# A change to a kernel

A Trainium2 kernel in raw Bass. Each change is traced through the code before it is run; then its result is given, and at the end why.

## The inputs

From the reference program:

~~~python
kernel_name = 'mk_xattn_ffn_d2_seqx_r4_27d458'
~~~

The reference program's inputs, by name, type and shape:

~~~text
x: float32 [8, 256, 256]
ctx_768: float32 [8, 256, 192]
L0_xattn_Wq: float32 [256, 512]
L0_xattn_Wk: float32 [192, 512]
L0_xattn_Wv: float32 [192, 512]
L0_xattn_Wo: float32 [512, 256]
L0_xattn_bo: float32 [256]
L0_ffn_ln1_w: float32 [256]
L0_ffn_ln1_b: float32 [256]
L0_ffn_w_qkv: float32 [256, 768]
L0_ffn_w_proj: float32 [256, 256]
L0_ffn_ln2_w: float32 [256]
L0_ffn_ln2_b: float32 [256]
L0_ffn_gate_w: float32 [256, 8]
L0_ffn_gate_b: float32 [8]
L0_ffn_w1: float32 [8, 256, 1024]
L0_ffn_w2: float32 [8, 1024, 256]
L1_xattn_Wq: float32 [256, 256]
L1_xattn_bq: float32 [256]
L1_xattn_Wk: float32 [192, 256]
L1_xattn_bk: float32 [256]
L1_xattn_Wv: float32 [192, 256]
L1_xattn_bv: float32 [256]
L1_ffn_router_W: float32 [256, 15]
L1_ffn_router_b: float32 [15]
L1_ffn_sW1: float32 [256, 256]
L1_ffn_sb1: float32 [256]
L1_ffn_sW2: float32 [256, 256]
L1_ffn_sb2: float32 [256]
L1_ffn_eW1: float32 [15, 256, 256]
L1_ffn_eb1: float32 [15, 256]
L1_ffn_eW2: float32 [15, 256, 256]
L1_ffn_eb2: float32 [15, 256]
~~~

## The kernel

This version passes the check below. Parts that the changes do not touch are left out, as marked.

~~~python
from contextlib import ExitStack
import concourse.bass as bass
from concourse import mybir
F32 = mybir.dt.float32
BF16 = mybir.dt.bfloat16
F16 = mybir.dt.float16
I32 = mybir.dt.int32
ALU = mybir.AluOpType
ACT = mybir.ActivationFunctionType
AX = mybir.AxisListType.X
P = 128
B, S, D = 8, 256, 256
NT = B * S // P
QT = S // P
KD = D // P
CP, KC = 96, 2
# ... lines 17 to 21 left out
E1, HID1, TOP1 = 15, 256, 3
# ... lines 23 to 29 left out
        self.eng, self.sem, self.base, self.k = eng, sem, base, 0
# ... lines 31 to 35 left out
def ge(eng, sem, value):
    if not isinstance(value, int) or value > 0:
        eng.wait_ge(sem, value)
class Carve:
    def __init__(self, region, words):
        self.region, self.words, self.at = region, words, 0
    def take(self, parts, *shape, dt=F32):
        n = 1
        for s in shape:
            n *= s
        w = n if dt in (F32, I32) else (n + 1) // 2
        v = self.region[0:parts, self.at:self.at + w]
        self.at += (w + 7) // 8 * 8
        assert self.at <= self.words, (self.at, self.words)
        if dt != F32:
            v = v.bitcast(dt)
        names = "abcd"[:len(shape)]
        if len(shape) > 1:
            v = v.rearrange("p (" + " ".join(names) + ") -> p " + " ".join(names), **dict(zip(names, shape)))
        return v
def tile2(t, b):
    return t[:, bass.ds(b * (QT * D), QT * D)]
def tile1(t, b, q):
    return t[:, bass.ds(b * (QT * D) + q * D, D)]
def layernorm(dve, ch, src, dst, ln, nth, done=None):
# ... lines 61 to 68 left out
    dve.tensor_scalar(var, mv[:, :, 1], EPS, None, ALU.add).then_inc(ln["var_ready"], 1)
    dve.wait_ge(ln["rstd_ready"], nth + 1)
    for q in range(QT):
        ins = dve.tensor_scalar(dst(q), src(q), mv[:, q, 0:1], rstd[:, q:q + 1], ALU.subtract, ALU.mult)
# ... lines 73 to 77 left out
def ln_stats(dve, ln, src, nth):
    for q in range(QT):
        dve.bn_stats(ln["stats"][:, q, :], src(q)).then_inc(ln["own"], 1)
def ln_variance(dve, ln, nth):
    dve.wait_ge(ln["own"], nth * 4 + 2)
    dve.memset(ln["spare"], 0.0)
    for q in range(QT):
        dve.bn_aggr(ln["mv"][:, q, :], ln["stats"][:, q, :]).then_inc(ln["own"], 1)
    dve.wait_ge(ln["own"], nth * 4 + 4)
    dve.tensor_scalar(ln["var"], ln["mv"][:, :, 1], EPS, None, ALU.add).then_inc(ln["var_ready"], 1)
# ... lines 88 to 90 left out
        ins = dve.tensor_scalar(dst(q), src(q), ln["mv"][:, q, 0:1], ln["rstd"][:, q:q + 1], ALU.subtract, ALU.mult)
    return ins
def ln_buffers(m, cv, tag):
    return dict(stats=cv.take(P, QT, 6), mv=cv.take(P, QT, 2), var=cv.take(P, QT), rstd=cv.take(P, QT),
                var_ready=m["sem"](tag + "var_ready"), rstd_ready=m["sem"](tag + "rstd_ready"), power=m["power"][:, :], spare=cv.take(P, 1), own=m["sem"](tag + "ln_own"))
# ... lines 96 to 98 left out
def build(nc, a, out):
    ctx = ExitStack()
    with ctx:
        def sb(name, shape, dt=F32):
            return ctx.enter_context(nc.sbuf_tensor(name, shape, dt))
        def sem(name):
            return ctx.enter_context(nc.semaphore(name))
# ... lines 106 to 110 left out
        W1WORDS = E0 * KD * HID0
        m["w1"] = sb("w1_all", [P, W1WORDS])
        m["w2"] = sb("w2_all", [P, W1WORDS])
        RW = 11000
        m["r"] = sb("r_all", [P, RW])
        m["RW"], m["W1WORDS"] = RW, W1WORDS
        m["ident"] = sb("ident", [P, P])
# ... lines 118 to 122 left out
        m["slots"] = sb("slots", [P, TOP1, NT], I32)
        m["owner"] = sb("owner", [P, 64], I32)
        m["top_p"] = sb("top_p", [P, TOP1, NT])
        m["cw"] = sb("cw", [P, NT, E1 + 1])
        m["psum"] = [ctx.enter_context(nc.psum_tensor(f"bank{i}", [P, 512], F32)) for i in range(8)]
        m["q_parts"] = nc.dram_tensor("q_parts", [2, 3, DH1, H1 // 2, 2 * S], BF16, kind="Internal").ap()
        m["k_parts"] = nc.dram_tensor("k_parts", [2, 6, DH1, H1 // 2, 2 * S], BF16, kind="Internal").ap()
        m["zs0"] = scratch("zs0", [TILES0 * P, D])
# ... lines 131 to 144 stand in the diff
        join1(nc, a, m, out)
def cross0(nc, a, m):
    cv, cr = Carve(m["w2"], m["W1WORDS"]), self0_weights(m)["carve"]
    n, W, FT = H0, DH0 + 1, H0 * DH0 // P
    wq, wo, bo = cv.take(P, KD, n * DH0), cv.take(P, FT, D), cv.take(P, D)
    wk, wv, ctxT = cv.take(CP, KC, n * DH0), cv.take(CP, KC, n * DH0), cv.take(CP, 2, KC, S)
# ... lines 151 to 153 left out
    pT = cr.take(P, 2, QT * S)
    p1 = pT.rearrange("p s n -> p (s n)").bitcast(BF16).rearrange("p (s k n two) -> p s k n two", s=2, k=QT, two=2)
    p2 = cr.take(P, 2, QT * S, dt=F16)
    v1, v2 = cr.take(P, 2, QT * n, W, dt=BF16), cr.take(P, 2, QT * n, W, dt=F16)
    nmax, rec, spare = cr.take(P, 2, QT), cr.take(P, 2, QT * 2), cr.take(P, 1)
# ... lines 159 to 167 stand in the diff
    NF, NTL = 7, 3
    def transposes(pe, bank, src):
        for k in range(2):
            for q in range(QT):
                ins = pe.transpose(bank[:, k * S + q * P:k * S + (q + 1) * P], src(k, q), ident[:, :])
# ... lines 173 to 209 left out
    def pe_side(pe, s, b, par, front, tail):
        f, t = b + 1, b - 1
        cx = ctxT[:, 1 - par]
        if front and s == 0:
            ge(pe, ctx_in[1 - par], 16 * ((f - (1 - par)) // 2) + 16 if isinstance(f, int) else 8 * (f - (1 - par)) + 16)
            ge(pe, f_act, NF * f)
            project(pe, f_ps[0], wk, KC, 0, cx).then_inc(f_job, 1)
        if front and s == 1:
            project(pe, f_ps[1], wk, KC, 2, cx).then_inc(f_job, 1)
# ... lines 219 to 229 left out
        if front and s in (6, 7):
            ge(pe, f_act, NF * f + 5)
            ge(pe, f_dve, 2 * f + 2)
            project(pe, f_ps[7 - s], wq, KD, 2 * (s - 6), xnT).then_inc(f_job, 1)
        if tail and s in (0, 2):
            ge(pe, att_done, (n // 2) * t + 2 + s)
            ge(pe, t_dve, NTL * t + s // 2)
            transposes(pe, t_ps, lambda k, q: att[:, q, (s + k) * P:(s + k + 1) * P]).then_inc(t_job, 1)
        if tail and s in (4, 5):
# ... lines 239 to 244 left out
            if s == 5:
                ins.then_inc(t_job, 1)
# ... lines 247 to 259 left out
    def act_E(act, b, h):
        ge(act, max_done, n * b + h + 1)
        ge(act, pt_full, n * b + h - 1)
        for q in range(QT):
            ins = act.activation(p[:, h % 2, q, :], s_ps[h % 2][:, q * S:(q + 1) * S], ACT.Exp,
                                 bias=nmax[:, h % 2, q:q + 1])
# ... lines 266 to 319 left out
    def dve_side(dve, s, b, par, front, tail):
# ... lines 321 to 324 left out
        if front and s == 1:
            ge(dve, f_job, NF * f - 2)
            ln_apply(dve, ln, lambda q: tile1(x, f, q), lambda q: xn[:, q, :], f).then_inc(xn_ready, 1)
        if front and s in (3, 4):
            i = s - 3
            ge(dve, f_act, NF * f + s)
            dve.tensor_tensor(v2[:, 1 - par, i * n:(i + 1) * n, 0:DH0], f_ps[i][:, :].rearrange("p (h w) -> p h w", h=n),
                              v1[:, 1 - par, i * n:(i + 1) * n, 0:DH0], ALU.subtract).then_inc(f_dve, 1)
        if tail and s in (1, 3):
            ge(dve, t_job, NTL * t + 1 + s // 2)
            dve.tensor_scalar(flat(attT[:, s - 1:s + 1, :]), t_ps[:, :], 1.0, None, ALU.mult).then_inc(t_dve, 1)
        if tail and s == 6:
            ge(dve, t_job, NTL * t + 3)
            ge(dve, bo_added, t + 1)
            dve.tensor_tensor(tile2(x, t), t_ps[:, :], tile2(x, t), ALU.add).then_inc(t_dve, 1)
# ... lines 340 to 352 left out
    def pool_turn(pool, b, par, front, heads, tail):
        if front:
            ln_power(pool, ln, b + 1)
            ge(pool, xn_ready, b + 2)
            pool.tensor_tensor(tile2(x, b + 1).rearrange("p (q d) -> p q d", q=QT),
                               tile2(x, b + 1).rearrange("p (q d) -> p q d", q=QT),
                               bo.unsqueeze(1).to_broadcast([P, QT, D]), ALU.add).then_inc(bo_added, 1)
    def turns(eng, turn):
# ... lines 361 to 364 left out
        with eng.Fori(1, B // 2 - 1) as i:
            turn(eng, i * 2 + 1, 1, True, True, True)
            turn(eng, i * 2 + 2, 0, True, True, True)
        turn(eng, B - 1, 1, False, True, True)
        turn(eng, B, 0, False, False, True)
# ... lines 370 to 383 stand in the diff
            wself = self0_weights(m)
            for name in ("wq", "wk", "wv", "wp", "ln1", "ln2", "ln2w", "ln2b", "gw", "gb"):
                src = a["s_" + name]
                if name in ("ln2w", "ln2b", "gb"):
                    src = src.partition_broadcast(P)
                sp.dma_start(wself[name], src).then_inc(m["w_self_in"], 16)
            w1v = m["w1"][:, :].rearrange("p (e n) -> p e n", e=E0)
            for b in range(B):
                if b + 2 < B:
                    sp.wait_ge(f_job, NF * b + 4)
                    sp.dma_start(ctxT[:, b % 2], a["ctxT"][b + 2]).then_inc(ctx_in[b % 2], 16)
                sp.dma_start(w1v[:, b, :], a["w1"][b]).then_inc(m["w1_in"], 16)
        @block.gpsimd
        def _(pool):
            pool.memset(v1.rearrange("p a g w -> p (a g) w")[:, :, DH0:W], 1.0).then_inc(start, 1)
            pool.memset(v2.rearrange("p a g w -> p (a g) w")[:, :, DH0:W], 0.0).then_inc(start, 1)
            pool.memset(m["power"][:, :], -0.5).then_inc(start, 1)
            pool.memset(m["cw"][:, :, :], 1.0).then_inc(start, 1)
            pool.memset(m["z"][:, :], 0.0).then_inc(start, 1)
            pool.wait_ge(start, 5)
            for name, tiles in (("zs0", TILES0), ("zs1", TILES1)):
                for t in range(0, tiles, NT):
                    k = min(NT, tiles - t)
# ... lines 407 to 420 stand in the diff
        def _(act):
            turns(act, act_turn)
        @block.vector
        def _(dve):
            dve.wait_ge(x_in, 16)
            turns(dve, dve_turn)
def self0_weights(m):
    cv = Carve(m["r"], m["RW"])
# ... lines 429 to 433 left out
def self0(nc, a, m):
    w = self0_weights(m)
    cv, cw = w["carve"], Carve(m["w2"], m["W1WORDS"])
    cw.at = m["W1WORDS"] // 2
# ... lines 438 to 440 left out
    pT = cv.take(P, 4, QT * S)
# ... lines 442 to 453 left out
    sem = m["sem"]
    ln = [ln_buffers(m, cv, f"s0_ln{i}_") for i in range(3)]
    (s_full, max_done, exp_done, pt_full, pt_ev, p2_dve, p2_pool, o_done, att_done, rec_ready, ones_set,
     f_job, f_act, f_dve, f_pool, t_job, t_act, t_dve, y0_ready, xn_ready, n2_ready, x_added, t_pool) = (
        sem("s0_" + s) for s in (
# ... lines 459 to 461 left out
    q_out, k_out = sem("s0_q_out"), sem("s0_k_out")
    half_in = [sem(f"s0_half_in{i}") for i in range(2)]
    qD, kD = m["q_parts"], m["k_parts"]
    s_ps, pt_ps, o_ps, f_ps, t_ps = m["psum"][0:2], m["psum"][2:4], m["psum"][4:6], m["psum"][6], m["psum"][7]
    x, z, ident = m["x"], m["z"], m["ident"]
# ... lines 467 to 578 left out
    def act_E(act, b, h):
        ge(act, max_done, n * b + h + 1)
        ge(act, pt_full, n * b + h - 1)
        for q in range(QT):
            ins = act.activation(p[:, h % 2, q, :], s_ps[h % 2][:, q * S:(q + 1) * S], ACT.Exp,
                                 bias=nmax[:, h % 2, q:q + 1])
# ... lines 585 to 589 left out
    def act_side(act, s, b, par, front, tail):
        f, t = b + 1, b - 1
        if front and s == 5:
            ge(act, f_job, 4 * f + 1)
            for k in range(KD):
                ins = act.activation(zT[:, k, :], f_ps[:, k * S:(k + 1) * S], ACT.Identity,
                                     bias=w["ln1"][:, 1, k:k + 1], scale=w["ln1"][:, 0, k:k + 1])
# ... lines 597 to 612 left out
        if tail and s == 13:
            ge(act, t_job, 4 * t + 3)
            for k in range(KD):
                ins = act.activation(z2T[:, k, :], t_ps[:, k * S:(k + 1) * S], ACT.Identity,
                                     bias=w["ln2"][:, 1, k:k + 1], scale=w["ln2"][:, 0, k:k + 1])
# ... lines 618 to 769 left out
    with nc.Block() as block:
        @block.sync
        def _(sp):
            w2v = m["w2"][:, :].rearrange("p (e n) -> p e n", e=E0)
            for e in range(E0 // 2):
                sp.dma_start(w2v[:, e, :], a["w2"][e]).then_inc(m["w2_in"], 16)
            sp_front(sp, 0, 0)
            sp_front(sp, 1, 1)
            with sp.Fori(0, B // 2 - 1) as i:
                sp_front(sp, i * 2 + 2, 0)
                sp_front(sp, i * 2 + 3, 1)
        @block.gpsimd
        def _(pool):
            pool.memset(v1.rearrange("p a g w -> p (a g) w")[:, :, DH1:W], 1.0).then_inc(ones_set, 1)
            pool.memset(v2.rearrange("p a g w -> p (a g) w")[:, :, DH1:W], 0.0).then_inc(ones_set, 1)
            pool.wait_ge(m["w_self_in"], 16 * NW)
            pool.wait_ge(m["zero_fill"], 16 * 6)
            pool.nop().then_inc(ones_set, 1)
            turns(pool, pool_turn)
        @block.tensor
        def _(pe):
            pe.wait_ge(ones_set, 3)
            pe.wait_ge(m["w_self_in"], 16 * NW)
            turns(pe, pe_turn)
        @block.scalar
        def _(act):
            act.wait_ge(m["w_self_in"], 16 * NW)
            turns(act, act_turn)
        @block.vector
        def _(dve):
            dve.wait_ge(ones_set, 3)
            dve.wait_ge(m["w_self_in"], 16 * NW)
            turns(dve, dve_turn)
def route(nc, a, m, which):
    E, top, tiles = (E0, 1, TILES0) if which == 0 else (E1, TOP1, TILES1)
    tag = f"r{which}_"
    cv = Carve(m["r"], m["RW"])
    if which == 0:
        cv.at = 4000
# ... lines 809 to 814 left out
    sem = m["sem"]
    own, oh_ready, rank_ready = sem(tag + "own"), sem(tag + "oh_ready"), sem(tag + "rank_ready")
    mask_in, slots_ready, sent = sem(tag + "mask_in"), sem(tag + "slots_ready"), sem(tag + "sent")
    lg = m["logits"][:, 0:NT * E].rearrange("p (t e) -> p t e", t=NT)
    ohb = m["oh_bf"][:, 0:NT * E]
# ... lines 820 to 825 stand in the diff
        return v.unsqueeze(1).to_broadcast([P, NT, E])
    with nc.Block() as block:
        @block.sync
        def _(sp):
            for dst, name in ((mask, "incl"), (rank, "rank"), (steps, "steps"), (jx, "jx")):
# ... lines 831 to 842 stand in the diff
            for t in range(NT - 1):
                pe.matmul(v[:, t + 1:NT, :], m["ones"][:, :],
# ... lines 845 to 857 stand in the diff
                dve.nop().then_inc(m["r1_shifted"], 1)
                dve.wait_ge(m["r1_exp"], 1)
                step(dve.tensor_reduce(mx, val, AX, ALU.add))
                step(dve.reciprocal(slotf, mx))
                step(dve.tensor_tensor(val, val, over_e(slotf), ALU.mult))
# ... lines 863 to 867 left out
                    step(dve.tensor_copy(m["top_p"][:, k, :], mx))
# ... lines 869 to 875 left out
            if which == 1:
# ... lines 877 to 879 left out
                step(dve.scalar_tensor_tensor(val, oh[2], -4.0, val, ALU.mult, ALU.add))
                step(dve.scalar_tensor_tensor(val, any_oh, 4.0, val, ALU.mult, ALU.add))
                step(dve.tensor_tensor(m["cw"][:, :, 0:E], oh[0],
                                       over_e(m["top_p"][:, 0, :]), ALU.mult))
                for k in (1, 2):
                    step(dve.tensor_tensor(eq, oh[k], over_e(m["top_p"][:, k, :]), ALU.mult))
                    step(dve.tensor_tensor(m["cw"][:, :, 0:E], m["cw"][:, :, 0:E], eq, ALU.add))
            dve.tensor_copy(ohb, total.rearrange("p t e -> p (t e)")).then_inc(oh_ready, 1)
            dve.wait_ge(rank_ready, 1)
            step(dve.tensor_reduce(cnt, counts.rearrange("p (t e) -> p e t", t=NT), AX, ALU.add))
            step(dve.tensor_tensor(cmp, cnt.unsqueeze(2).to_broadcast([P, E, NC]),
                                   steps.unsqueeze(1).to_broadcast([P, E, NC]), ALU.is_gt))
            step(dve.tensor_reduce(padded, cmp, AX, ALU.add))
            step(dve.tensor_tensor(lt, mask, padded.unsqueeze(1).to_broadcast([P, E, E]), ALU.mult))
            step(dve.tensor_reduce(end, lt, AX, ALU.add))
# ... lines 895 to 897 left out
            for k in range(top):
                step(dve.tensor_tensor(val, eq, oh[k], ALU.mult))
                step(dve.tensor_reduce(slotf, val, AX, ALU.add))
                step(dve.tensor_copy(m["slots"][:, k, :], slotf))
                dve.nop().then_inc(slots_ready, 1)
            step(dve.tensor_tensor(own_cmp, jx.unsqueeze(2).to_broadcast([P, tiles, E]),
                                   end.unsqueeze(1).to_broadcast([P, tiles, E]), ALU.is_ge))
# ... lines 905 to 915 stand in the diff
            for k in range(top):
                pool.wait_ge(slots_ready, k + 1)
                for t in range(NT):
                    pool.indirect_dma_start(zs, bass.IndirectOffsetOnAxis(m["slots"][:, k, t:t + 1], 0),
                                            src[:, t * D:(t + 1) * D], None).then_inc(sent, 16)
            pool.wait_ge(sent, 16 * NT * top)
def moe(nc, a, m, which):
    E, HID, tiles = (E0, HID0, TILES0) if which == 0 else (E1, HID1, TILES1)
    MK = HID // P
# ... lines 925 to 927 left out
    cv = Carve(m["r"], m["RW"])
# ... lines 929 to 933 left out
    if which == 0:
        w1, w2 = m["w1"][:, 0:E * KD * HID], m["w2"][:, 0:E * MK * D]
    else:
        w1, w2 = m["w1"][:, 0:E * KD * HID], m["w1"][:, E * KD * HID:E * KD * HID + E * MK * D]
        b1T = cv.take(P, E, MK)
# ... lines 939 to 946 stand in the diff
    def T(pe, j, u, behind):
        p = u % 2
        pe.wait_ge(z_in[u], 16 * ((j - u) // U) + 16 if isinstance(j, int) else j * (16 // U) + (16 - 16 // U * u))
        if behind:
            pe.wait_ge(zT_ready, j)
        for k in range(KD):
            ins = pe.transpose(t_ps[:, k * P:(k + 1) * P], zt[:, u, k * P:(k + 1) * P], m["ident"][:, :])
        ins.then_inc(t_full, 1)
# ... lines 955 to 957 left out
    def H(pe, j, u, behind, e):
        p = u % 2
        pe.wait_ge(zT_ready, j + 1)
        if behind:
            pe.wait_ge(hid_ready, j)
# ... lines 963 to 966 left out
        ins.then_inc(h_full, 1)
    def G(pe, j, u, behind):
        p = u % 2
        pe.wait_ge(hid_ready, j + 1)
        if behind:
            pe.wait_ge(hT_ready, j)
        for i in range(MK):
            ins = pe.transpose(g_ps[i // 4][:, i % 4 * P:(i % 4 + 1) * P], hid[:, p, i * P:(i + 1) * P], m["ident"][:, :])
        ins.then_inc(g_full, 1)
    def Y(pe, j, u, behind, e):
        p = u % 2
        pe.wait_ge(hT_ready, j + 1)
        if behind:
            pe.wait_ge(y_ready, j - 1)
# ... lines 981 to 983 left out
        ins.then_inc(y_full, 1)
    def act_T(act, j, u):
        p = u % 2
        act.wait_ge(t_full, j + 1)
        act.copy(zT[:, p, :, :].rearrange("p k s -> p (k s)"), t_ps[:, 0:KD * P]).then_inc(zT_ready, 1)
    def act_H(act, j, u):
        p = u % 2
        act.wait_ge(h_full, j + 1)
# ... lines 992 to 994 left out
        ins.then_inc(hid_ready, 1)
    def dve_G(dve, j, u, e):
        p = u % 2
        dve.wait_ge(g_full, j + 1)
# ... lines 999 to 1006 left out
        ins.then_inc(hT_ready, 1)
    def dve_Y(dve, j, u, behind):
        dve.wait_ge(y_full, j + 1)
        if behind:
            dve.wait_ge(y_out[u], (j - u) * (16 // U))
        dve.tensor_copy(y[:, u, :], y_ps[u % 2][:, 0:D]).then_inc(y_ready, 1)
    def load(sp, j, u):
        sp.dma_start(zt[:, u, :], zs[bass.ds(j * P, P), :]).then_inc(z_in[u], 16)
    def store(sp, j, u):
        sp.wait_ge(y_ready, j + 1)
        sp.dma_start(ys[bass.ds(j * P, P), :], y[:, u, :]).then_inc(y_out[u], 16)
    TURNS = (tiles - 3) // U
    AHEAD = U + 1
    def sp_step(sp, j, u, more):
        if more:
            sp.wait_ge(t_full, j + AHEAD - U + 1)
# ... lines 1023 to 1039 left out
            dve_G(dve, j + 1, (u + 1) % U, e)
        dve_Y(dve, j, u, behind)
    with nc.Block() as block:
# ... lines 1043 to 1049 stand in the diff
            load(sp, U, 0)
            for j in range(U):
                sp_step(sp, j, j, True)
            with sp.Fori(1, TURNS - 1) as i:
                for u in range(U):
                    sp_step(sp, i * U + u, u, True)
            for j in range(U * (TURNS - 1), tiles):
                sp_step(sp, j, j % U, j + AHEAD < tiles)
            for u in range(U):
                sp.wait_ge(y_out[u], 16 * ((tiles + U - 1 - u) // U))
        @block.tensor
        def _(pe):
            if which == 0:
# ... lines 1063 to 1069 stand in the diff
            H(pe, 0, 0, False, e[0])
            T(pe, 2, 2, True)
            H(pe, 1, 1, True, e[1])
            G(pe, 0, 0, False)
            for j in range(U):
                pe_step(pe, j, j, j >= 2, e[j + 2], e[j])
            with pe.Fori(1, TURNS) as i:
                e = owners(mybir.EngineType.PE, i * U, U + 2)
                for u in range(U):
                    pe_step(pe, i * U + u, u, True, e[u + 2], e[u])
            e = list(owners(mybir.EngineType.PE, U * TURNS, tiles - U * TURNS)) + 2 * [None]
            for j in range(U * TURNS, tiles):
                pe_step(pe, j, j % U, True, e[j + 2 - U * TURNS], e[j - U * TURNS], tiles - j)
        @block.scalar
        def _(act):
            act_T(act, 0, 0)
            act_T(act, 1, 1)
            act_H(act, 0, 0)
            act_T(act, 2, 2)
            act_H(act, 1, 1)
            with act.Fori(0, TURNS) as i:
                for u in range(U):
                    act_step(act, i * U + u, u)
            for j in range(U * TURNS, tiles):
                act_step(act, j, j % U, tiles - j)
# ... lines 1095 to 1101 stand in the diff
                dve_step(dve, j, j, False, e[j + 1])
            with dve.Fori(1, TURNS) as i:
                e = owners(mybir.EngineType.DVE, i * U, U + 1)
                for u in range(U):
                    dve_step(dve, i * U + u, u, True, e[u + 1])
# ... lines 1107 to 1135 stand in the diff
    (kvq_job, att_job, ffn_job, kvq_act, att_act, ffn_act, kvq_dve, att_max, rec_ready, x3_ready, ffn_dve, xn_ready,
     n3_ready, z_kept, ones_set, w_in) = (sem("c1_" + s) for s in (
# ... lines 1138 to 1143 stand in the diff
    lg = m["logits"][:, 0:NT * E1]
    def transposes(pe, bank, src):
# ... lines 1146 to 1149 left out
    def product(pe, bank, width, lhsT, rhs, n):
        for i in range(2):
            for k in range(n):
                ins = pe.matmul(bank[:, i * width:(i + 1) * width], lhsT(i, k), rhs(i, k), start=(k == 0), stop=(k == n - 1))
        return ins
    def tile(t, i):
        return t[:, i * P:(i + 1) * P]
    def pe_turn(pe, b, par, first, second, third):
        f, t = b + 1, b - 1
        cx = ctxT[:, 1 - par]
        if second:
            ge(pe, kvq_act, 3 * b + 3)
            ge(pe, att_act, 2 * b - 1)
            product(pe, s_ps, S, lambda q, k: tile(qT[:, k], q), lambda q, k: kT[:, k, :], KD).then_inc(att_job, 1)
        if first:
            ge(pe, ctx_in[1 - par], 16 * ((f - (1 - par)) // 2) + 16 if isinstance(f, int) else 8 * (f - (1 - par)) + 16)
            ge(pe, kvq_act, 3 * f)
            product(pe, kq_ps, S, lambda i, k: tile(wk[:, k], i), lambda i, k: cx[:, k, :], KC).then_inc(kvq_job, 1)
        if third:
            ge(pe, n3_ready, t + 1)
            ge(pe, ffn_act, 2 * t)
            transposes(pe, xh_ps, n3).then_inc(ffn_job, 1)
        if second:
            ge(pe, att_act, 2 * b + 1)
            transposes(pe, pt_ps, p).then_inc(att_job, 1)
# ... lines 1175 to 1185 stand in the diff
            ge(pe, kvq_dve, b + 1)
            ge(pe, x3_ready, b)
            for q in range(QT):
                for kt in range(QT):
# ... lines 1190 to 1206 stand in the diff
            ge(act, att_max, b + 1)
            ge(act, att_job, 3 * b - 1)
            for q in range(QT):
                ins = act.activation(p[:, q, :], s_ps[:, q * S:(q + 1) * S], ACT.Exp, bias=nmax[:, q:q + 1])
            ins.then_inc(att_act, 1)
        if first:
            ge(act, kvq_job, 4 * f + 1)
            for i in range(KD):
# ... lines 1215 to 1230 stand in the diff
            ge(act, kvq_job, 4 * f + 4)
            for i in range(KD):
                ins = act.activation(qT[:, i, :], kq_ps[:, i * S:(i + 1) * S], ACT.Identity, bias=bqs[:, i:i + 1],
                                     scale=D ** -0.5)
            ins.then_inc(kvq_act, 1)
    def dve_turn(dve, b, par, first, second, third):
        f, t = b + 1, b - 1
        if second:
            ge(dve, att_job, 3 * b + 1)
# ... lines 1240 to 1251 stand in the diff
        if second:
            ge(dve, att_job, 3 * b + 3)
# ... lines 1254 to 1265 left out
        if first:
            ge(dve, kvq_job, 4 * f + 3)
            dve.tensor_tensor(v[:, :, 0:D], vl_ps[:, :].rearrange("p (q d) -> p q d", q=QT),
# ... lines 1269 to 1279 stand in the diff
        if second:
            ln_power(pool, ln[1], b)
            ge(pool, n3_ready, b + 1)
            pool.tensor_tensor(pool_spare, m["power"][:, 0:1], m["power"][:, 0:1], ALU.mult)
            pool.tensor_copy(tile2(z, b), n3.rearrange("p q d -> p (q d)")).then_inc(z_kept, 1)
# ... lines 1285 to 1294 left out
    with nc.Block() as block:
        @block.sync
        def _(sp):
            for dst, name in ((wk, "wk1"), (wv, "wv1"), (wq, "wq1"), (bqk, "bqk1"), (sw1, "sw1"), (sw2, "sw2"), (rw, "rw"),
                              (sb1, "sb1")):
                sp.dma_start(dst, a[name]).then_inc(w_in, 16)
            sp.dma_start(bv, a["bv1"].partition_broadcast(P)).then_inc(w_in, 16)
            sp.dma_start(rb, a["rb"].partition_broadcast(P)).then_inc(w_in, 16)
            for f in range(2):
                sp.dma_start(ctxT[:, f], a["ctxT"][f]).then_inc(ctx_in[f], 16)
            n = E1 * KD * HID1
            sp.dma_start(m["w1"][:, 0:n], a["ew1"]).then_inc(m["we_in"], 16)
            sp.dma_start(m["w1"][:, n:2 * n], a["ew2"]).then_inc(m["we_in"], 16)
            with sp.Fori(0, B // 2 - 1) as i:
                for par in range(2):
                    sp.wait_ge(kvq_job, i * 8 + (4 * par + 3))
                    sp.dma_start(ctxT[:, par], a["ctxT"][bass.ds(i * 2 + (par + 2), 1)].rearrange("o p k s -> (o p) k s"))\
                      .then_inc(ctx_in[par], 16)
# ... lines 1313 to 1318 stand in the diff
            pe.wait_ge(w_in, 160)
            pe.wait_ge(ones_set, 2)
            turns(pe, pe_turn)
        @block.scalar
        def _(act):
            act.wait_ge(w_in, 160)
            act.mul(bqs, bqk[:, 0, :], D ** -0.5).then_inc(ones_set, 1)
            turns(act, act_turn)
        @block.vector
        def _(dve):
# ... lines 1329 to 1390 stand in the diff
    from concourse import mybir as mb
    from concourse.bass_utils import run_bass_kernel_spmd as run
# ... lines 1393 to 1426 left out
    for i, (e, tiles) in enumerate(((E0, TILES0), (E1, TILES1))):
# ... lines 1428 to 1437 left out
    got = np.asarray(r.results[0]["out"])
    return np.ascontiguousarray(got.reshape(P, NT, D).transpose(1, 0, 2)).reshape(B, S, D)
~~~

## The check

Each version is built for the chip and then run in the instruction-level simulator with its race detector on. The run must end, and the outputs must be finite and agree with the reference within bounds. A version can fail by a data race, a semaphore race, a deadlock, NaN or inf, wrong values, a read of memory that it has not written, or a refusal by the build. The simulator fills memory that was never written with NaN and refuses most reads of bytes that still belong to an earlier tile.

## Change 1, to the kernel above

~~~diff
--- before.py
+++ after.py
@@ -131,14 +131,13 @@
         m["ys0"] = scratch("ys0", [TILES0 * P, D])
         m["zs1"] = scratch("zs1", [TILES1 * P, D])
         m["ys1"] = scratch("ys1", [TILES1 * P, D])
-        for s in ("const_in", "w1_in", "w2_in", "w_self_in", "zero_fill", "w_cross1_in", "we_in"):
+        for s in ("const_in", "w1_in", "w2_in", "w_self_in", "zero_fill", "we_in"):
             m[s] = sem(s)
         m["sem"] = sem
         cross0(nc, a, m)
         self0(nc, a, m)
         route(nc, a, m, 0)
         moe(nc, a, m, 0)
-        join0(nc, a, m)
         cross1(nc, a, m)
         route(nc, a, m, 1)
         moe(nc, a, m, 1)
@@ -159,9 +158,9 @@
     ln = ln_buffers(m, cr, "c0_")
     sem = m["sem"]
     (s_full, max_done, exp_done, pt_full, pt_ev, p2_done, o_done, att_done, rec_ready, f_job, f_act, f_dve, t_job,
-     t_dve, xn_ready, bo_added, start, x_in, wq_in, wkv_in, wo_in) = (sem("c0_" + s) for s in (
+     t_dve, xn_ready, bo_added, start, x_in, w_in) = (sem("c0_" + s) for s in (
          "s_full", "max_done", "exp_done", "pt_full", "pt_ev", "p2_done", "o_done", "att_done", "rec_ready", "f_job",
-         "f_act", "f_dve", "t_job", "t_dve", "xn_ready", "bo_added", "start", "x_in", "wq_in", "wkv_in", "wo_in"))
+         "f_act", "f_dve", "t_job", "t_dve", "xn_ready", "bo_added", "start", "x_in", "w_in"))
     ctx_in = [sem(f"c0_ctx_in{i}") for i in range(2)]
     ps, x, ident = m["psum"], m["x"], m["ident"]
     s_ps, pt_ps, o_ps, f_ps, t_ps = ps[0:2], ps[2], ps[3:5], ps[5:7], ps[7]
@@ -370,14 +369,14 @@
     with nc.Block() as block:
         @block.sync
         def _(sp):
-            sp.dma_start(wk, a["wk0"]).then_inc(wkv_in, 16)
+            sp.dma_start(wk, a["wk0"]).then_inc(w_in, 16)
             sp.dma_start(ctxT[:, 0], a["ctxT"][0]).then_inc(ctx_in[0], 16)
-            sp.dma_start(wv, a["wv0"]).then_inc(wkv_in, 16)
+            sp.dma_start(wv, a["wv0"]).then_inc(w_in, 16)
             sp.dma_start(x[:, :], a["x"]).then_inc(x_in, 16)
             sp.dma_start(m["ident"][:, :], a["ident"]).then_inc(m["const_in"], 16)
-            sp.dma_start(wq, a["wq0"]).then_inc(wq_in, 16)
-            sp.dma_start(wo, a["wo0"]).then_inc(wo_in, 16)
-            sp.dma_start(bo, a["bo0"].partition_broadcast(P)).then_inc(wo_in, 16)
+            sp.dma_start(wq, a["wq0"]).then_inc(w_in, 16)
+            sp.dma_start(wo, a["wo0"]).then_inc(w_in, 16)
+            sp.dma_start(bo, a["bo0"].partition_broadcast(P)).then_inc(w_in, 16)
             sp.dma_start(ctxT[:, 1], a["ctxT"][1]).then_inc(ctx_in[1], 16)
             sp.dma_start(m["upper"][:, :], a["upper"]).then_inc(m["const_in"], 16)
             sp.dma_start(m["ones"][:, :], a["ones"]).then_inc(m["const_in"], 16)
@@ -407,14 +406,12 @@
                     pool.dma_start(m[name][t * P:(t + k) * P, :].rearrange("(t p) d -> p t d", p=P),
                                    m["z"][:, 0:k * D].rearrange("p (t d) -> p t d", d=D))\
                         .then_inc(m["zero_fill"], 16)
-            pool.wait_ge(wo_in, 32)
+            pool.wait_ge(w_in, 16 * 5)
             turns(pool, pool_turn)
         @block.tensor
         def _(pe):
-            pe.wait_ge(wkv_in, 32)
+            pe.wait_ge(w_in, 16 * 5)
             pe.wait_ge(m["const_in"], 48)
-            pe.wait_ge(wq_in, 16)
-            pe.wait_ge(wo_in, 32)
             pe.wait_ge(start, 5)
             turns(pe, pe_turn)
         @block.scalar
@@ -820,6 +817,13 @@
     ranks, counts = m["psum"][0][:, 0:NT * E], m["psum"][1][:, 0:NT * E]
     zs = m[f"zs{which}"]
     src = m["z"]
+    if which == 1:
+        w = ffn1_buffers(m)
+        sw1, sw2, sb1, x3T, cs = w["sw1"], w["sw2"], w["sb1"], w["x3T"], w["carve"]
+        shT, b2, cwT = cs.take(P, B, KD, S), cs.take(E1 + 1, D), cs.take(E1 + 1, NT, P)
+        h_full, h_ready, cw_full, cwT_ready, y_full, y_added = (sem("s1_" + t) for t in (
+            "h_full", "h_ready", "cw_full", "cwT_ready", "y_full", "y_added"))
+        ps, x = m["psum"], m["x"]
     def over_e(v):
         return v.unsqueeze(2).to_broadcast([P, NT, E])
     def over_t(v):
@@ -831,12 +835,23 @@
                 n = dst.free_size()
                 flat = dst if len(dst.shape) == 2 else dst.rearrange("p a b -> p (a b)")
                 sp.dma_start(flat, a[name + str(which)].partition_broadcast(P)).then_inc(mask_in, 16)
+            if which == 1:
+                sp.dma_start(b2, a["b2"]).then_inc(mask_in, 16)
             if which == 0:
                 w2v = m["w2"][:, :].rearrange("p (e n) -> p e n", e=E0)
                 for e in range(E0 // 2, E0):
                     sp.dma_start(w2v[:, e, :], a["w2"][e]).then_inc(m["w2_in"], 16)
         @block.tensor
         def _(pe):
+            if which == 1:
+                for b in range(B):
+                    if b >= 2:
+                        pe.wait_ge(h_ready, b - 1)
+                    for i in range(KD):
+                        for k in range(KD):
+                            ins = pe.matmul(ps[2 + b % 2][:, i * S:(i + 1) * S], sw1[:, k, i * P:(i + 1) * P],
+                                            x3T[:, k, b * S:(b + 1) * S], start=(k == 0), stop=(k == KD - 1))
+                    ins.then_inc(h_full, 1)
             pe.wait_ge(oh_ready, 1)
             pe.matmul(ranks, m["upper"][:, :], ohb, start=True, stop=False)
             v = ranks.rearrange("p (t e) -> p t e", t=NT)
@@ -845,13 +860,31 @@
                           ohb[:, t * E:(t + 1) * E].unsqueeze(1).to_broadcast([P, NT - 1 - t, E]),
                           start=False, stop=(t == NT - 2))
             pe.matmul(counts, m["ones"][:, :], ohb, start=True, stop=True).then_inc(rank_ready, 1)
+            if which == 1:
+                pe.wait_ge(slots_ready, 1)
+                for j in range(4):
+                    for t in range(4):
+                        ins = pe.transpose(ps[4 + j][0:E1 + 1, t * P:(t + 1) * P], m["cw"][:, 4 * j + t, :], m["ident"][:, :])
+                    ins.then_inc(cw_full, 1)
+                pe.wait_ge(mask_in, 80)
+                pe.wait_ge(h_ready, B)
+                for b in range(B):
+                    pe.wait_ge(cwT_ready, b // 2 + 1)
+                    if b >= 2:
+                        pe.wait_ge(y_added, b - 1)
+                    for q in range(QT):
+                        y = ps[2 + b % 2][:, q * D:(q + 1) * D]
+                        for k in range(KD):
+                            pe.matmul(y, shT[:, b, k, q * P:(q + 1) * P], sw2[:, k, :], start=(k == 0), stop=False)
+                        ins = pe.matmul(y, cwT[:, QT * b + q, :], b2, start=False, stop=True)
+                    ins.then_inc(y_full, 1)
         @block.vector
         def _(dve):
             ch = Chain(dve, own, 0)
             def step(ins):
                 ch.done(ins)
                 ch.wait()
-            dve.wait_ge(mask_in, 64)
+            dve.wait_ge(mask_in, 64 if which == 0 else 80)
             if which == 1:
                 step(dve.tensor_reduce(mx, lg, AX, ALU.max))
                 step(dve.tensor_tensor(val, lg, over_e(mx), ALU.subtract))
@@ -905,11 +938,25 @@
             step(dve.tensor_reduce(own_f, own_cmp, AX, ALU.add))
             step(dve.tensor_scalar(own_f, own_f, float(E - 1), None, ALU.min))
             step(dve.tensor_copy(m["owner"][:, 0:tiles], own_f))
+            if which == 1:
+                for b in range(B):
+                    dve.wait_ge(y_full, b + 1)
+                    dve.tensor_tensor(tile2(x, b), tile2(x, b), ps[2 + b % 2][:, :], ALU.add).then_inc(y_added, 1)
         if which == 1:
             @block.scalar
             def _(act):
                 act.wait_ge(m["r1_shifted"], 1)
                 act.activation(val, val, ACT.Exp).then_inc(m["r1_exp"], 1)
+                for b in range(B):
+                    act.wait_ge(h_full, b + 1)
+                    for i in range(KD):
+                        ins = act.activation(shT[:, b, i, :], ps[2 + b % 2][:, i * S:(i + 1) * S], ACT.Relu,
+                                             bias=sb1[:, i:i + 1])
+                    ins.then_inc(h_ready, 1)
+                for j in range(4):
+                    act.wait_ge(cw_full, j + 1)
+                    act.copy(cwT[:, 4 * j:4 * j + 4, :].rearrange("p t s -> p (t s)"), ps[4 + j][0:E1 + 1, :])\
+                       .then_inc(cwT_ready, 1)
         @block.gpsimd
         def _(pool):
             pool.wait_ge(m["zero_fill"], 16 * 6)
@@ -939,8 +986,8 @@
     sem = m["sem"]
     z_in = [sem(tag + f"z_in{i}") for i in range(U)]
     y_out = [sem(tag + f"y_out{i}") for i in range(U)]
-    t_full, zT_ready, h_full, hid_ready, g_full, hT_ready, y_full, y_ready, b_in = (
-        sem(tag + s) for s in ("t_full", "zT_ready", "h_full", "hid_ready", "g_full", "hT_ready", "y_full", "y_ready", "b_in"))
+    t_full, zT_ready, h_full, hid_ready, g_full, hT_ready, y_full, y_ready = (
+        sem(tag + s) for s in ("t_full", "zT_ready", "h_full", "hid_ready", "g_full", "hT_ready", "y_full", "y_ready"))
     ps = m["psum"]
     t_ps, h_ps, g_ps, y_ps = ps[0], ps[1:3], ps[3:5], ps[5:7]
     zs, ys = m[f"zs{which}"], m[f"ys{which}"]
@@ -1043,7 +1090,7 @@
         @block.sync
         def _(sp):
             if which == 1:
-                sp.dma_start(b1T.rearrange("p e k -> p (e k)"), a["eb1T"]).then_inc(b_in, 16)
+                sp.dma_start(b1T.rearrange("p e k -> p (e k)"), a["eb1T"]).then_inc(m["we_in"], 16)
             for j in range(U):
                 load(sp, j, j)
             sp.wait_ge(t_full, 1)
@@ -1063,7 +1110,7 @@
                 pe.wait_ge(m["w1_in"], 16 * E0)
                 pe.wait_ge(m["w2_in"], 16 * E0)
             else:
-                pe.wait_ge(m["we_in"], 32)
+                pe.wait_ge(m["we_in"], 48)
             e = owners(mybir.EngineType.PE, 0, U + 2)
             T(pe, 0, 0, False)
             T(pe, 1, 1, True)
@@ -1095,7 +1142,7 @@
         @block.vector
         def _(dve):
             if which == 1:
-                dve.wait_ge(b_in, 16)
+                dve.wait_ge(m["we_in"], 48)
             e = owners(mybir.EngineType.DVE, 0, U + 1)
             dve_G(dve, 0, 0, e[0])
             for j in range(U):
@@ -1107,29 +1154,21 @@
             e = list(owners(mybir.EngineType.DVE, U * TURNS, tiles - U * TURNS)) + [None]
             for j in range(U * TURNS, tiles):
                 dve_step(dve, j, j % U, True, e[j + 1 - U * TURNS], tiles - j)
-def join0(nc, a, m):
-    cv = Carve(m["w1"], m["W1WORDS"])
-    got = cv.take(P, NT, D)
-    sem = m["sem"]
-    row_in, joined = sem("j0_row_in"), sem("j0_joined")
-    with nc.Block() as block:
-        @block.gpsimd
-        def _(pool):
-            for t in range(NT):
-                pool.indirect_dma_start(got[:, t, :], None, m["ys0"],
-                                        bass.IndirectOffsetOnAxis(m["slots"][:, 0, t:t + 1], 0)).then_inc(row_in, 16)
-        @block.vector
-        def _(dve):
-            dve.wait_ge(row_in, 16 * NT)
-            dve.tensor_tensor(m["x"][:, :], m["x"][:, :], got.rearrange("p t d -> p (t d)"), ALU.add).then_inc(joined, 1)
+def ffn1_buffers(m):
+    cv = Carve(m["w2"], m["W1WORDS"])
+    w = dict(sw1=cv.take(P, KD, D), sw2=cv.take(P, KD, D), sb1=cv.take(P, KD), x3T=cv.take(P, KD, B * S))
+    w["carve"] = cv
+    return w
+ROW_GROUPS = ((0,), (1,), (2, 3), (4, 5, 6, 7))
 def cross1(nc, a, m):
-    cv = Carve(m["w2"], m["W1WORDS"])
+    w = ffn1_buffers(m)
+    sw1, sw2, sb1, x3T, cv = w["sw1"], w["sw2"], w["sb1"], w["x3T"], w["carve"]
+    got = Carve(m["r"], m["RW"]).take(P, NT, D)
     wq, wk, wv = cv.take(P, KD, D), cv.take(CP, KC, D), cv.take(CP, KC, D)
-    sw1, sw2, rw = cv.take(P, KD, D), cv.take(P, KD, D), cv.take(P, KD, E1)
-    bqk, bqs, bv, rb, sb1 = cv.take(P, 2, KD), cv.take(P, KD), cv.take(P, D), cv.take(P, E1), cv.take(P, KD)
+    rw, bqk, bqs, bv, rb = cv.take(P, KD, E1), cv.take(P, 2, KD), cv.take(P, KD), cv.take(P, D), cv.take(P, E1)
     ctxT, xn, xnT, n3 = cv.take(CP, 2, KC, S), cv.take(P, QT, D), cv.take(P, KD, S), cv.take(P, QT, D)
     qT, kT, v = cv.take(P, KD, S), cv.take(P, KD, S), cv.take(P, QT, D + 1)
-    p, pT, x3T, shT = cv.take(P, QT, S), cv.take(P, QT, S), cv.take(P, KD, S), cv.take(P, KD, S)
+    p, pT, x3_now = cv.take(P, QT, S), cv.take(P, QT, S), cv.take(P, KD, S)
     nmax, rec, spare, pool_spare = cv.take(P, QT), cv.take(P, QT), cv.take(P, 1), cv.take(P, 1)
     ln = [ln_buffers(m, cv, f"c1_ln{i}_") for i in range(2)]
     sem = m["sem"]
@@ -1138,6 +1177,7 @@
          "kvq_job", "att_job", "ffn_job", "kvq_act", "att_act", "ffn_act", "kvq_dve", "att_max", "rec_ready", "x3_ready",
          "ffn_dve", "xn_ready", "n3_ready", "z_kept", "ones_set", "w_in"))
     ctx_in = [sem(f"c1_ctx_in{i}") for i in range(2)]
+    row_in, x2_ready = [sem(f"c1_row_in{i}") for i in range(4)], sem("c1_x2_ready")
     m["r1_shifted"], m["r1_exp"] = sem("r1_shifted"), sem("r1_exp")
     ps, ident, x, z = m["psum"], m["ident"], m["x"], m["z"]
     s_ps, pt_ps, o_ps, kq_ps, vl_ps, xy_ps, xh_ps = ps[0], ps[1], ps[2:4], ps[4], ps[5], ps[6], ps[7]
@@ -1175,11 +1215,11 @@
         if third:
             ge(pe, ffn_act, 2 * t + 1)
             ge(pe, kvq_dve, b + 1 if second else b)
-            product(pe, vl_ps, E1, lambda q, k: tile(x3T[:, k], q), lambda q, k: rw[:, k, :], KD).then_inc(ffn_job, 1)
-            product(pe, xh_ps, S, lambda i, k: tile(sw1[:, k], i), lambda i, k: x3T[:, k, :], KD).then_inc(ffn_job, 1)
+            product(pe, vl_ps, E1, lambda q, k: tile(x3_now[:, k], q),
+                    lambda q, k: rw[:, k, :], KD).then_inc(ffn_job, 1)
         if first:
             ge(pe, xn_ready, f + 1)
-            ge(pe, ffn_dve, 2 * (b - 1))
+            ge(pe, kvq_act, 3 * f - 1)
             transposes(pe, xy_ps, xn).then_inc(kvq_job, 1)
         if second:
             ge(pe, att_act, 2 * b + 2)
@@ -1190,17 +1230,10 @@
                     ins = pe.matmul(o_ps[q][:, 0:D + 1], tile(pT[:, kt], q), v[:, kt, :], start=(kt == 0), stop=(kt == QT - 1))
             ins.then_inc(att_job, 1)
         if first:
-            ge(pe, ffn_dve, 2 * b - 1)
+            ge(pe, ffn_dve, b)
             product(pe, vl_ps, D, lambda q, k: tile(cx[:, k], q), lambda q, k: wv[:, k, :], KC).then_inc(kvq_job, 1)
             ge(pe, kvq_act, 3 * f + 2)
             product(pe, kq_ps, S, lambda i, k: tile(wq[:, k], i), lambda i, k: xnT[:, k, :], KD).then_inc(kvq_job, 1)
-        if third:
-            ge(pe, ffn_act, 2 * t + 2)
-            if first:
-                ge(pe, kvq_act, 3 * f + 2)
-            else:
-                ge(pe, ffn_dve, 2 * t)
-            product(pe, xy_ps, D, lambda q, k: tile(shT[:, k], q), lambda q, k: sw2[:, k, :], KD).then_inc(ffn_job, 1)
     def act_turn(act, b, par, first, second, third):
         f, t = b + 1, b - 1
         if second:
@@ -1215,16 +1248,13 @@
                 ins = act.activation(kT[:, i, :], kq_ps[:, i * S:(i + 1) * S], ACT.Identity, bias=bqk[:, 1, i:i + 1])
             ins.then_inc(kvq_act, 1)
         if third:
-            ge(act, ffn_job, 4 * t + 1)
-            act.copy(x3T.rearrange("p k s -> p (k s)"), xh_ps[:, :]).then_inc(ffn_act, 1)
+            ge(act, ffn_job, 2 * t + 1)
+            act.copy(x3_now.rearrange("p k s -> p (k s)"), xh_ps[:, :]).then_inc(ffn_act, 1)
         if second:
             ge(act, att_job, 3 * b + 2)
             act.copy(pT.rearrange("p k s -> p (k s)"), pt_ps[:, :]).then_inc(att_act, 1)
         if third:
-            ge(act, ffn_job, 4 * t + 3)
-            for i in range(KD):
-                ins = act.activation(shT[:, i, :], xh_ps[:, i * S:(i + 1) * S], ACT.Relu, bias=sb1[:, i:i + 1])
-            ins.then_inc(ffn_act, 1)
+            act.copy(x3T[:, :, bass.ds(t * S, S)], xh_ps[:, :].rearrange("p (k s) -> p k s", k=KD)).then_inc(ffn_act, 1)
         if first:
             ge(act, kvq_job, 4 * f + 2)
             act.copy(xnT.rearrange("p k s -> p (k s)"), xy_ps[:, :]).then_inc(kvq_act, 1)
@@ -1240,12 +1270,19 @@
             dve.tensor_reduce(nmax, s_ps[:, :].rearrange("p (q k) -> p q k", q=QT), AX, ALU.max, negate=True)\
                .then_inc(att_max, 1)
         if first:
+            for i, group in enumerate(ROW_GROUPS):
+                if f == group[0] if isinstance(f, int) else i == len(ROW_GROUPS) - 1:
+                    ge(dve, row_in[i], 16 * QT * len(group))
+            dve.tensor_tensor(tile2(x, f), tile2(x, f), got[:, bass.ds(f * QT, QT), :].rearrange("p q d -> p (q d)"),
+                              ALU.add).then_inc(x2_ready, 1)
+            ge(dve, x2_ready, f + 1)
+            dve.memset(spare, 0.0)
             ln_stats(dve, ln[0], lambda q: tile1(x, f, q), f)
             ln_variance(dve, ln[0], f)
             ge(dve, kvq_job, 4 * f - 2)
             ln_apply(dve, ln[0], lambda q: tile1(x, f, q), lambda q: xn[:, q, :], f).then_inc(xn_ready, 1)
         if third:
-            ge(dve, ffn_job, 4 * t + 2)
+            ge(dve, ffn_job, 2 * t + 2)
             dve.tensor_tensor(lg[:, bass.ds(t * (QT * E1), QT * E1)].rearrange("p (q e) -> p q e", q=QT),
                               vl_ps[:, 0:QT * E1].rearrange("p (q e) -> p q e", q=QT),
                               rb.unsqueeze(1).to_broadcast([P, QT, E1]), ALU.add).then_inc(ffn_dve, 1)
@@ -1269,11 +1306,8 @@
                               bv.unsqueeze(1).to_broadcast([P, QT, D]), ALU.add).then_inc(kvq_dve, 1)
         if second:
             ge(dve, z_kept, b)
-            ge(dve, ffn_job, 4 * b - 3)
+            ge(dve, ffn_job, 2 * b - 1)
             ln_apply(dve, ln[1], lambda q: tile1(x, b, q), lambda q: n3[:, q, :], b).then_inc(n3_ready, 1)
-        if third:
-            ge(dve, ffn_job, 4 * t + 4)
-            dve.tensor_tensor(tile2(x, t), xy_ps[:, :], tile2(x, t), ALU.add).then_inc(ffn_dve, 1)
     def pool_turn(pool, b, par, first, second, third):
         if first:
             ln_power(pool, ln[0], b + 1)
@@ -1313,6 +1347,10 @@
         @block.gpsimd
         def _(pool):
             pool.memset(v[:, :, D:D + 1], 1.0).then_inc(ones_set, 1)
+            for i, group in enumerate(ROW_GROUPS):
+                for t in range(group[0] * QT, (group[-1] + 1) * QT):
+                    pool.indirect_dma_start(got[:, t, :], None, m["ys0"],
+                                            bass.IndirectOffsetOnAxis(m["slots"][:, 0, t:t + 1], 0)).then_inc(row_in[i], 16)
             turns(pool, pool_turn)
         @block.tensor
         def _(pe):
@@ -1329,62 +1367,37 @@
             dve.wait_ge(w_in, 160)
             turns(dve, dve_turn)
 def join1(nc, a, m, out):
-    cv = Carve(m["w2"], m["W1WORDS"])
-    got = cv.take(P, TOP1, NT, D)
-    b2 = cv.take(E1 + 1, D)
-    cwT = cv.take(E1 + 1, NT, P)
+    got = Carve(m["w2"], m["W1WORDS"]).take(P, TOP1, NT, D)
     sem = m["sem"]
-    row_in, b_in, cw_full, cwT_ready, bias_full, joined, stored = (
-        sem("j1_" + s) for s in ("row_in", "b_in", "cw_full", "cwT_ready", "bias_full", "joined", "stored"))
-    ps, x = m["psum"], m["x"]
+    groups = [range(0, 6), range(6, 10), range(10, 14), range(14, NT)]
+    row_in, joined, stored = [sem(f"j1_row_in{i}") for i in range(len(groups))], sem("j1_joined"), sem("j1_stored")
+    x = m["x"]
     with nc.Block() as block:
         @block.sync
         def _(sp):
-            sp.dma_start(b2, a["b2"]).then_inc(b_in, 16)
             for b in range(B):
                 sp.wait_ge(joined, (QT * TOP1) * (b + 1))
                 sp.dma_start(out[:, b * QT * D:(b + 1) * QT * D], tile2(x, b)).then_inc(stored, 16)
             sp.wait_ge(stored, 16 * B)
         @block.gpsimd
         def _(pool):
-            for t in range(NT):
-                for k in range(TOP1):
-                    pool.indirect_dma_start(got[:, k, t, :], None, m["ys1"],
-                                            bass.IndirectOffsetOnAxis(m["slots"][:, k, t:t + 1], 0)).then_inc(row_in, 16)
-        @block.tensor
-        def _(pe):
-            for j in range(4):
-                for t in range(4):
-                    ins = pe.transpose(ps[j][0:E1 + 1, t * P:(t + 1) * P], m["cw"][:, 4 * j + t, :], m["ident"][:, :])
-                ins.then_inc(cw_full, 1)
-            pe.wait_ge(b_in, 16)
-            pe.wait_ge(cwT_ready, 4)
-            for b in range(B):
-                if b >= 4:
-                    pe.wait_ge(joined, QT * TOP1 * (b - 3))
-                for q in range(QT):
-                    ins = pe.matmul(ps[4 + b % 4][:, q * D:(q + 1) * D], cwT[:, QT * b + q, :], b2, start=True, stop=True)
-                ins.then_inc(bias_full, 1)
-        @block.scalar
-        def _(act):
-            for j in range(4):
-                act.wait_ge(cw_full, j + 1)
-                act.copy(cwT[:, 4 * j:4 * j + 4, :].rearrange("p t s -> p (t s)"), ps[j][0:E1 + 1, :]).then_inc(cwT_ready, 1)
+            for i, group in enumerate(groups):
+                for t in group:
+                    for k in range(TOP1):
+                        pool.indirect_dma_start(got[:, k, t, :], None, m["ys1"],
+                                                bass.IndirectOffsetOnAxis(m["slots"][:, k, t:t + 1], 0)).then_inc(row_in[i], 16)
         @block.vector
         def _(dve):
-            own = sem("j1_own")
-            for b in range(B):
-                dve.wait_ge(bias_full, b + 1)
-                dve.tensor_tensor(tile2(x, b), tile2(x, b), ps[4 + b % 4][:, :], ALU.add).then_inc(own, 1)
-                dve.wait_ge(own, b + 1)
-                dve.wait_ge(row_in, 16 * NT * TOP1)
-                for k in range(TOP1):
-                    for q in range(QT):
-                        t = QT * b + q
-                        if k:
-                            dve.wait_ge(joined, QT * TOP1 * b + QT * k - (QT - 1 - q))
-                        dve.scalar_tensor_tensor(x[:, t * D:(t + 1) * D], got[:, k, t, :], m["top_p"][:, k, t:t + 1],
-                                                 x[:, t * D:(t + 1) * D], ALU.mult, ALU.add).then_inc(joined, 1)
+            for i, group in enumerate(groups):
+                dve.wait_ge(row_in[i], 16 * TOP1 * len(group))
+                for t0 in range(group[0], group[-1] + 1, QT):
+                    for k in range(TOP1):
+                        tiles = [t for t in (t0, t0 + 1) if t in group]
+                        for t in tiles:
+                            if k:
+                                dve.wait_ge(joined, TOP1 * t0 + len(tiles) * (k - 1) + (t - t0) + 1)
+                            dve.scalar_tensor_tensor(x[:, t * D:(t + 1) * D], got[:, k, t, :], m["top_p"][:, k, t:t + 1],
+                                                     x[:, t * D:(t + 1) * D], ALU.mult, ALU.add).then_inc(joined, 1)
 def kernel(**inputs):
     import numpy as np
     import concourse.bacc as bacc
~~~

### Trace

1. The diff, hunk by hunk.
- build: drops `w_cross1_in` and the call to `join0`.
- cross0: `wq_in`, `wkv_in`, `wo_in` merge into `w_in`; Pool and PE wait for `16 * 5`.
- route(1): new `shT`, `b2`, `cwT` carved after `ffn1_buffers`; six semaphores; `b2` load on `mask_in`; PE hidden products in banks 2 and 3, transposes in banks 4 to 7, output products in banks 2 and 3; DVE wait 80 and adds into `x`; ACT Relu and `cwT` copies.
- moe: `b_in` merges into `we_in`, waits at 48.
- `join0` removed; `ffn1_buffers` and `ROW_GROUPS` added.
- cross1: `got` in `r`, `x3_now`, `row_in[0..3]`, `x2_ready`; `ffn_job` falls to 2 and `ffn_dve` to 1 per batch; the `xy_ps` product goes.
- join1: the bias path goes; four `row_in` groups.

2. cross0 `w_in`: the DMAs are wk, wv, wq, wo, bo, 5 × 16 = 80, and both printed waits use 80, the full count. Any use of the old names in the omitted lines cannot be checked.

3. moe `we_in`: two cross1 loads plus `eb1T` give 48, and PE and DVE both wait 48. For which = 0 nothing changes.

4. `mask_in` in route(1): four loads plus `b2` give 80; DVE and PE wait 80. The Trainium skill, "DMA: Bandwidth & Descriptors", warns that a partial count on a shared semaphore does not show which DMA landed; both waits take the total.

5. Aliasing in `w2`. In words: sw1 0–511, sw2 512–1023, sb1 1024–1031, x3T 1032–5127. In route(1) `shT` takes 4096 (5128–9223), `b2` 256, `cwT` 2048, ending at 11528. These overlay cross1's wq and later buffers, which belong to the previous block. The first four buffers are written in cross1 at the same offsets: sw1, sw2, sb1 by DMA, x3T by ACT for t = 0..7. The value of `W1WORDS` is not printed, but old join1 carved 12288 + 256 + 2048 words from it, so 11528 fits. cross1 drops the old `x3T` and `shT` (1024 words) and adds 4096 + 512. `got` takes 4096 of 11000 words in `r`. Ordering between blocks is not printed.

6. cross1 `ffn_job`: the transposes give 2t+1, the router product 2t+2. ACT waits `2 * t + 1` before both `xh_ps` copies, DVE waits `2 * t + 2` before the logits. `ffn_act` stays at 2 per batch. PE overwrites `xh_ps` after `ge(pe, ffn_act, 2 * t)`, both copies of t−1, and reads `x3_now` after `2 * t + 1`.

Can ACT overwrite `x3_now` for t while the product of t−1 still reads it? The wait is for job 2t+1, which counts the product 2t as well. Closed by that count. `n3` is rewritten after `ffn_job >= 2 * b - 1`, the transposes of t = b−1.

7. `vl_ps` (bank 5). The V product waits `ge(pe, ffn_dve, b)`. In turn b the logits of t = b−1 bring the count to b: turn 1 needs 1, turn 6 needs 6. DVE reaches the logits after `ln_apply`, which needs `kvq_job >= 4 * f - 2` from the previous turn, and after the router product, issued earlier in PE's turn. No cycle forms. The router product keeps its `kvq_dve` wait.

8. `xy_ps` (bank 6) now has one writer. `kvq_act` counts kT 3f+1, xnT 3f+2, qT 3f+3, so `3 * f - 1` is the xnT copy of f−1: f = 1 needs 2, f = 7 needs 20. The removed product took its `xy_ps` waits with it, and no other reader remains.

9. Row groups. Counts are 32, 32, 64, 128 for tiles 0–1, 2–3, 4–7, 8–15, matching `16 * QT * len(group)`. An integer f waits only when it opens a group; a register f waits only on group 3.

cross1's `turns` (lines 1285 to 1294) is left out. With the printed cross0 shape, `Fori(1, 3)` covers b = 3..6, so f = 4..7 are registers and wait on `row_in[3]`, while f = 0..3 are integers: f = 2 waits on group 2 and f = 3 follows on the same queue. The grouping fits that shape exactly. A loop starting lower would leave group 2 unwaited; the printed lines do not show one.

The add into `x` is followed by `ge(dve, x2_ready, f + 1)` before `ln_stats`. Pool issues the 16 gathers before its turns with no wait on DVE, so nothing blocks.

10. route(1) hidden stage. PE writes bank 2 + b%2 after `h_ready >= b - 1`: b = 2 needs 1 (batch 0 read), b = 7 needs 6 (batch 5). ACT waits `h_full >= b + 1`, but first `r1_shifted`, which depends only on `mask_in` and DVE. ACT's Exp precedes the Relus, so DVE's chain to `oh_ready` never waits on PE. The two groups per bank run in sequence, each with its own start.

11. Ranks and counts sit in banks 0 and 1, untouched by the new work. `cw` is written by `step(...)` before `oh_ready`, which PE has waited on, so the transposes read finished data; column 15 holds the cross0 memset of 1.0. `slots_ready` comes from `dve.nop()`. The Trainium skill, "PSUM — Partial Sum Buffer", says an increment on a trailing nop is no completion signal, but here `ch.wait()` precedes the nop, and `oh_ready` rides on an engine instruction. Bank 4+j is read after `cw_full >= j + 1`.

12. Output stage. PE waits `h_ready >= 8`, which frees banks 2 and 3 and completes `shT`. `cwT_ready >= b // 2 + 1` covers tiles 2b and 2b+1: b = 0 needs copy 0, b = 7 needs copy 3 (tiles 12–15). `y_added >= b - 1` frees the bank. Each q group is start, accumulate, then the 16-row bias matmul into the same columns, finished before the next start in that bank. DVE reads one PSUM input after `y_full`, and its adds follow its routing steps, which need from PE only `rank_ready`, raised earlier. Pool scatters `z`, never `x`.

13. Values. The logits and `z` come from `n3`, computed before the old shared-expert add, so moving that add later keeps the sum. The bias term is added once, now in route(1).

14. join1. Groups hold 6, 4, 4, 2 tiles, waits 288, 192, 192, 96. Every pair is whole. For t0 = 0, k = 1: t = 0 needs 1, t = 1 needs 2. For t0 = 14, k = 2: 42 + 2 + 1 = 45 and 46, the k = 1 increments of tiles 14 and 15. The store of b waits 6(b+1), ending at 48. `got` (12288 words) overlays sw1 and x3T two blocks after their last use.

15. Semaphores: three more names go in cross0, build and moe terms (2 + 1 + 2), join0 drops 2, join1 goes from 8 to 6; cross1 adds 5 and route adds 6, a net gain of 2. The total cannot be formed.

16. No printed line shows a fault. The riskiest new access is DVE's read of `got` in cross1, closed by `ge(dve, row_in[i], 16 * QT * len(group))` on full per-group counts. What remains open is the unprinted `turns`, the `w2` capacity and the semaphore total. The version should pass.

Verdict before the run: it passes the check (chance of passing: 77 in 100).

### Result

The version passed the check.

## Why change 1 passed

A near version failed with a semaphore race:

~~~text
SemaphoreRace: PE (I-11319) waits for semaphore $220 r1_oh_ready >= 1, which can be met by DVE (I-11490) (incremented it to 1) and also by DVE (I-11491) (incremented it to 2): on hardware the wait may pass after either.
~~~

From that version to this one:

~~~diff
--- before.py
+++ after.py
@@ -862,5 +862,5 @@
             pe.matmul(counts, m["ones"][:, :], ohb, start=True, stop=True).then_inc(rank_ready, 1)
             if which == 1:
-                pe.wait_ge(oh_ready, 2)
+                pe.wait_ge(slots_ready, 1)
                 for j in range(4):
                     for t in range(4):
@@ -919,6 +919,4 @@
                     step(dve.tensor_tensor(m["cw"][:, :, 0:E], m["cw"][:, :, 0:E], eq, ALU.add))
             dve.tensor_copy(ohb, total.rearrange("p t e -> p (t e)")).then_inc(oh_ready, 1)
-            if which == 1:
-                dve.nop().then_inc(oh_ready, 1)
             dve.wait_ge(rank_ready, 1)
             step(dve.tensor_reduce(cnt, counts.rearrange("p (t e) -> p e t", t=NT), AX, ALU.add))
~~~

The easiest place to break was the new PE read of `m["cw"]` in route(1), which has to follow DVE's writes to it. Those writes go through `step`, whose `ch.wait()` holds DVE until each has finished. The `ohb` copy that raises `oh_ready` is therefore issued after them, and PE has passed `pe.wait_ge(oh_ready, 1)` before its transposes. `pe.wait_ge(slots_ready, 1)` adds a signal sent later still, behind `rank_ready` and another `step`.

The near version instead added `dve.nop().then_inc(oh_ready, 1)` straight after the copy, with no wait between them, and waited for 2. Its message names the older wait, `r1_oh_ready >= 1` on PE (I-11319), which DVE (I-11490) or DVE (I-11491) can meet; these are likely the copy and the nop. The rule comes from the message: a wait must not be satisfiable by either of two unordered increments. The Trainium skill, "PSUM — Partial Sum Buffer", agrees: a nop's increment fires once earlier instructions are dispatched, not completed. PE could then read `ohb` before the copy landed (not run on a chip).

Here `oh_ready` has one increment per route. `slots_ready` is also raised by nops and also has a wait at 1, but no compute instruction raises it, and each nop stands behind the `ch.wait()` of the `m["slots"]` copy, so its increment follows the finished copy.

The trace in hindsight. Step 11 decided it: `cw` is finished through `step` before `oh_ready`, and `ch.wait()` precedes the `slots_ready` nop. Step 16 ranked the `got` read as riskiest, while the near version broke at step 11's place.

Step 15 is false: "three more names go in cross0, build and moe terms (2 + 1 + 2)". cross0 loses 2, build 1, and moe 1 name built twice, so 5 semaphores go; the net gain of 2 stands.

Step 9 rested on the left-out `turns` of cross1, step 5 on the unprinted value of `W1WORDS` and block ordering, step 11 on the left-out `Chain`. The pass settles the `turns` shape, the `w2` capacity and the semaphore total for the build and simulator.

To carry over. When a change adds a cross-engine signal, list every increment of the chosen semaphore and every existing wait on it, since a second increment can meet an older, lower wait. An increment on a nop counts as completion only where a wait that covers the producer, or a drain, stands before that nop.
